# Stack rows regrouped, with the first two head pairs of batch 0 placed by TensorE permutation matmuls through four borrowed PSUM banks

A Trainium2 kernel in raw Bass, reviewed for correctness before it was run.

## The reference

~~~python
import numpy as np
import jax
import jax.numpy as jnp
def _softmax(x, axis=-1):
    return jax.nn.softmax(x, axis=axis)
def _gelu(x):
    return jax.nn.gelu(x, approximate=True)
def _silu(x):
    return jax.nn.silu(x)
def _sigmoid(x):
    return jax.nn.sigmoid(x)
def _layernorm(x, axis=-1, eps=1e-05):
    m = jnp.mean(x, axis=axis, keepdims=True)
    v = jnp.var(x, axis=axis, keepdims=True)
    return (x - m) / jnp.sqrt(v + eps)
def _scatter_add(tgt, idx, src, axis=0):
    return tgt.at[idx].add(src)
def _segment_sum(src, seg, n):
    return jax.ops.segment_sum(src, seg, n)
kernel_name = 'mk_adaln_d1_jaxref_r8_5af3c6'
def setup_inputs(seed: int=0):
    np.random.seed(seed)
    _w = jnp.asarray
    def _L0_attn_setup():
        import jax, jax.numpy as jnp
        import numpy as np
        B, T, D_MODEL, N_HEADS = (2, 256, 128, 16)
        key = jax.random.key(seed)
        ks = jax.random.split(key, 5)
        w_scale = 0.02
        return {'x': jax.random.normal(ks[0], (B, T, D_MODEL), jnp.float32), 'Wq': jax.random.normal(ks[1], (D_MODEL, D_MODEL), jnp.float32) * w_scale, 'Wk': jax.random.normal(ks[2], (D_MODEL, D_MODEL), jnp.float32) * w_scale, 'Wv': jax.random.normal(ks[3], (D_MODEL, D_MODEL), jnp.float32) * w_scale, 'Wo': jax.random.normal(ks[4], (D_MODEL, D_MODEL), jnp.float32) * w_scale}
    _L0_attn_in = _L0_attn_setup()
    def _L0_ffn_setup():
        import jax, jax.numpy as jnp
        import numpy as np
        B, S, H, E = (2, 1024, 128, 8)
        SCALE = 0.5
        key = jax.random.key(seed)
        k1, k2 = jax.random.split(key)
        x = jax.random.normal(k1, (B, S, H), dtype=jnp.float32)
        gate_w = jax.random.normal(k2, (E, H), dtype=jnp.float32) * 0.02
        coeff = SCALE * (1.0 + 0.05 * jnp.arange(E, dtype=jnp.float32))
        expert_w = coeff[:, None, None] * jnp.eye(H, dtype=jnp.float32)
        return {'x': x, 'gate_w': gate_w, 'expert_w': expert_w}
    _L0_ffn_in = _L0_ffn_setup()
    _L0_c = _w((lambda *s: np.random.randn(*s).astype(np.float32) * 0.05)(4, 128))
    _L0_wmod = _w((lambda *s: np.random.randn(*s).astype(np.float32) * 0.05)(128, 6 * 128) * 128 ** (-0.5))
    _d = {'L0_attn_x': _L0_attn_in['x'], 'L0_attn_Wq': _L0_attn_in['Wq'], 'L0_attn_Wk': _L0_attn_in['Wk'], 'L0_attn_Wv': _L0_attn_in['Wv'], 'L0_attn_Wo': _L0_attn_in['Wo'], 'L0_ffn_gate_w': _L0_ffn_in['gate_w'], 'L0_ffn_expert_w': _L0_ffn_in['expert_w'], 'L0_c': _L0_c, 'L0_wmod': _L0_wmod}
    _x0 = _d['L0_attn_x']
    _d['L0_attn_x'] = jax.random.normal(jax.random.fold_in(jax.random.key(seed), 1), (4, 512, 128), dtype=_x0.dtype)
    del _x0
    return _d
def reference(L0_attn_x, L0_attn_Wq, L0_attn_Wk, L0_attn_Wv, L0_attn_Wo, L0_ffn_gate_w, L0_ffn_expert_w, L0_c, L0_wmod):
    def _L0_attn_ref(x, Wq, Wk, Wv, Wo):
        import jax, jax.numpy as jnp
        import numpy as np
        B, T, D_MODEL, N_HEADS = (2, 256, 128, 16)
        Bv, Tv, _ = x.shape
        H = N_HEADS
        D = D_MODEL // H
        q = (x @ Wq.T).reshape(Bv, Tv, H, D).transpose(0, 2, 1, 3)
        k = (x @ Wk.T).reshape(Bv, Tv, H, D).transpose(0, 2, 1, 3)
        v = (x @ Wv.T).reshape(Bv, Tv, H, D).transpose(0, 2, 1, 3)
        scale = jnp.sqrt(jnp.asarray(D, jnp.float32))
        scores = jnp.einsum('bhqd,bhkd->bhqk', q, k) / scale
        slopes = jnp.asarray([2.0 ** (-8.0 * h / H) for h in range(1, H + 1)], jnp.float32)
        pos = jnp.arange(Tv)
        dist = jnp.abs(pos[None, :] - pos[:, None]).astype(jnp.float32)
        bias = -dist[None, :, :] * slopes[:, None, None]
        causal_mask = jnp.triu(jnp.ones((Tv, Tv), dtype=bool), 1)
        bias = jnp.where(causal_mask[None, :, :], -jnp.inf, bias)
        scores = scores + bias[None]
        attn = jax.nn.softmax(scores, axis=-1)
        out = jnp.einsum('bhqk,bhkd->bhqd', attn, v)
        out = out.transpose(0, 2, 1, 3).reshape(Bv, Tv, D_MODEL)
        return out @ Wo.T
    def _L0_ffn_ref(x, gate_w, expert_w):
        import jax, jax.numpy as jnp
        import numpy as np
        B, S, H, E = (2, 1024, 128, 8)
        SCALE = 0.5
        scores = jnp.einsum('bsh,eh->bse', x, gate_w)
        chosen = jnp.argmax(scores, axis=-1)
        onehot = jax.nn.one_hot(chosen, gate_w.shape[0], dtype=x.dtype)
        expert_out = jnp.einsum('bsh,efh->bsef', x, expert_w)
        return x + jnp.einsum('bsef,bse->bsf', expert_out, onehot)
    x = L0_attn_x
    mod = (_silu(L0_c) @ L0_wmod).reshape(L0_c.shape[0], 6, 1, -1)
    sa, ca, ga, sb, cb, gb = (mod[:, 0], mod[:, 1], mod[:, 2], mod[:, 3], mod[:, 4], mod[:, 5])
    ga = (2 * (ga >= 0) - 1) * jnp.maximum(jnp.abs(ga), 0.25)
    gb = (2 * (gb >= 0) - 1) * jnp.maximum(jnp.abs(gb), 0.25)
    h = _layernorm(x, axis=-1) * (1 + ca) + sa
    x = x + ga * _L0_attn_ref(h, L0_attn_Wq, L0_attn_Wk, L0_attn_Wv, L0_attn_Wo)
    h = _layernorm(x, axis=-1) * (1 + cb) + sb
    x = x + gb * _L0_ffn_ref(h, L0_ffn_gate_w, L0_ffn_expert_w)
    return x
_drawn_inputs = setup_inputs
def setup_inputs(seed=0):
    import zlib
    import numpy as np
    out = dict(_drawn_inputs(seed))
    spreads = {}
    factors = {'L0_attn_Wq': 8.0,
     'L0_attn_Wk': 8.0,
     'L0_attn_Wv': 8.0,
     'L0_attn_Wo': 8.0,
     'L0_ffn_gate_w': 4.057}
    for name, (base, spread) in spreads.items():
        noise = np.random.default_rng([zlib.crc32(name.encode()), seed]).standard_normal(out[name].shape)
        drawn = base * np.exp(spread * noise) if base else spread * noise
        out[name] = jnp.asarray(drawn.astype(out[name].dtype))
    for name, factor in factors.items():
        out[name] = (out[name] * factor).astype(out[name].dtype)
    return out
~~~

## The kernel before

This version passed the check below.

Parts that the change does not touch are left out, as marked.

~~~python
import concourse.bass as bass
from concourse import mybir
from contextlib import ExitStack
def adaln_block(nc, x, wqT, wkT, wvT, woT, gwT, ewT, cT, wmod, qbias, kbias, kones, qmask, kmask, ident, identb, causal,
                order, out):
    f32, bf16, i32 = mybir.dt.float32, mybir.dt.bfloat16, mybir.dt.int32
    ALU, ACT, AX = mybir.AluOpType, mybir.ActivationFunctionType, mybir.AxisListType
    B, T, D = x.shape
    H = 16
    DH = D // H
    E = gwT.shape[1]
    TT = T // 128
    PAIRS = H // 2
    QUADS = H // 4
    NP = B * PAIRS
    EPS = 1e-5
    R_PROD, R_HEAD = 6, 54
    R_MAX = 2 * R_HEAD
    R_MASK = R_MAX + 4
    R_END = R_MASK + 7
    QPART = [0, 1, 2, 0, 1, 0]
    KPART = [2, 1, 0, 1, 0, 0]
    NPROD = len(QPART)
    RUNS = [(0, 3), (3, 2), (5, 1)]
    MAX_AT = 1
    LAG = 4
    AB, BB = 3, 2
    PW = 1280
    BSTEP = [[(t, t, 128, 128 * t) for t in range(TT)],
             [(0, 1, 384, 0), (2, 3, 128, 384)],
             [(1, 2, 256, 0)]]
    ASTEP = [[(3, 512, 0)], [(2, 384, 0), (0, 128, 384)], [(1, 256, 0)]]
    WIDTH = [512, 512, 256]
    P_AT = [0, 512, 1024]
    SIDE = {(7, 2): [("norm2", 1)], (0, 0): [("gate", 2)], (0, 2): [("gate_onehot", 2)],
            (2, 0): [("norm1", -1)], (2, 2): [("query", -1)], (3, 2): [("key", -1)], (4, 2): [("value", -1)],
            (5, 2): [("attn", 1)], (6, 1): [("outproj", 1)],
            (7, 0): [("expert_back", 2)]}
    FEED = {(3, 0): 0, (3, 1): 1, (3, 2): 2, (4, 1): 3, (4, 2): 4, (5, 1): 5, (5, 2): 6, (6, 1): 7}
    FEED_LAST = {(3, 1): 0, (3, 2): 1, (4, 1): 2, (4, 2): 3, (6, 0): 4, (6, 2): 5, (7, 0): 6, (7, 1): 7}
    BY_POOL = {(b, e) for b in range(B - 1) for e in ([4, 7] if b < B - 2 else [4, 5, 6, 7])}
    MASKS = [[(b, e) for b in range(B - 1) for e in range(E) if ((b, e) in BY_POOL) == pool] for pool in (False, True)]
    STORE, FETCH = {(3, 2): 0, (4, 2): 1}, {(4, 0): 0, (5, 0): 1}
    LAST = 8 * (B + 1) + 7 + 1
    VALUES = [[(0, 1, 256, 512)], [(0, 3, 128, 768), (2, 3, 128, 896)], [(1, 2, 256, 1024)],
              [(0, 0, 128, 0), (1, 1, 128, 128)], [(2, 2, 128, 256), (3, 3, 128, 384)]]
    LAST_VALUE = (len(VALUES) - 1, VALUES[-1][-1][0])
    def value_step(g, k):
        u, step = divmod(3 * (g - LAG - 1) + k - 2, 6)
        return (u, step) if 0 <= u < NP // 2 and step < len(VALUES) else None
    def feed(g, k, early=0):
        g, k = divmod(3 * g + k + early, 3)
        b = g // 8 - 2
        e = (FEED_LAST if b == B - 2 else FEED).get((g % 8, k))
# ... lines 55 to 72 left out
    PLACES = [(-1, 0)] + [(g, k) for g in range(LAST) for k in range(3)]
    BY_DVE = {"heads_back", "outproj", "gate", "expert_back"}
    USES = [t for p in PLACES for t in tasks(*p)]
    USE = {t: n for n, t in enumerate(USES)}
    def emptied(n):
        dve = sum(name in BY_DVE for name, _ in USES[:n])
        return dve, n - dve
    def by_dve(name, n):
        return emptied(USE[name, n] + 1)[0]
    def by_act(name, n):
        return emptied(USE[name, n] + 1)[1]
    NORMS = [("norm1", 0)]
    for g in range(LAST):
        for k in range(3):
            if g % 8 == 0 and k == 1 and g // 8 + 1 < B:
                NORMS.append(("norm1", g // 8 + 1))
            NORMS += [("norm2", b) for name, b in tasks(g, k) if name == "outproj"]
    ctx = ExitStack()
    with ctx:
        def sb(name, shape, dt=f32):
            return ctx.enter_context(nc.sbuf_tensor(name, shape, dt))
        def pb(name):
            return ctx.enter_context(nc.psum_tensor(name, [128, 512], f32))
        def sem(name):
            return ctx.enter_context(nc.semaphore(name))
        wq_sb, wk_sb, wv_sb, wo_sb = (sb(n, [D, D]) for n in ("wq_sb", "wk_sb", "wv_sb", "wo_sb"))
        gw_sb = sb("gw_sb", [D, E])
        ew_in = sb("ew_in", [D, E, D])
        ew_sb = sb("ew_sb", [D, E, D])
        wmod_sb = sb("wmod_sb", [D, 6 * D])
        ident_sb = sb("ident_sb", [128, 128])
        identb_sb = sb("identb_sb", [128, 128], bf16)
        causal_sb = sb("causal_sb", [128, 512])
        order_sb = sb("order_sb", [128, E])
        c_sb, c_exp, c_silu = sb("c_sb", [D, B]), sb("c_exp", [D, B]), sb("c_silu", [D, B])
        mod_sb = sb("mod_sb", [D, 6, B])
        gates = sb("gates", [D, 2, B])
        gate_sign, gate_size = sb("gate_sign", [D, 2, B]), sb("gate_size", [D, 2, B])
        x_sb = sb("x_sb", [128, B, TT, D])
        stats = sb("stats", [128, TT, 6])
        meanvar = sb("meanvar", [128, TT, 2])
        var_eps = sb("var_eps", [128, TT])
        half_bits = sb("half_bits", [128, TT], i32)
        rstd = sb("rstd", [128, TT])
        newton = sb("newton", [128, TT])
        normed = sb("normed", [128, TT, D])
        hT = sb("hT", [D, T])
        proj = sb("proj", [128, 2, T])
        rest = sb("rest", [128, 2, T])
        parts = sb("parts", [128, 2, 3, T], bf16)
        q_stack = [sb(f"q_stack{i}", [128, PAIRS * T], bf16) for i in range(2)]
        k_stack = [sb(f"k_stack{i}", [128, 2 * PAIRS * T], bf16) for i in range(2)]
        v_aug = sb("v_aug", [128, 2, TT, H, 32])
        scored = sb("scored", [128, 4, 512], bf16)
# ... lines 127 to 142 left out
        rank = sb("rank", [128, TT, E])
        onehot = sb("onehot", [128, TT, E], bf16)
        onehotT = sb("onehotT", [E, T], bf16)
        chosen = sb("chosen", [128, E, T], bf16)
        masked = sb("masked", [D, 4, T])
        result = sb("result", [128, TT, D])
        scratch = nc.dram_tensor("parts_scratch", [B, 2, 128, NPROD, T], bf16).ap()
        onehot_dram = nc.dram_tensor("onehot_scratch", [B, E, T], bf16).ap()
        a_bank = [pb(f"a_bank{i}") for i in range(AB)]
        b_bank = [pb(f"b_bank{i}") for i in range(BB)]
        v_bank = pb("v_bank")
        e_bank = pb("e_bank")
        side = pb("side")
        def key_bank(b):
            return side if b else a_bank[0]
        ALL_BANKS = a_bank + b_bank + [v_bank, e_bank, side]
        loaded_x = sem("loaded_x")
        loaded_c = sem("loaded_c")
        loaded_ident = sem("loaded_ident")
        loaded_mod = sem("loaded_mod")
        loaded_attn = sem("loaded_attn")
        loaded_causal = sem("loaded_causal")
        loaded_w = sem("loaded_w")
        loaded_rows = [sem(f"loaded_rows{i}") for i in range(2)]
        v_cleared = sem("v_cleared")
        k_cleared = [sem(f"k_cleared{i}") for i in range(2)]
        experts_ready = sem("experts_ready")
        silu_exp = sem("silu_exp")
        silu_done = sem("silu_done")
        mod_summed = sem("mod_summed")
        mod_copied = sem("mod_copied")
        mod_ready = sem("mod_ready")
        gates_ready = sem("gates_ready")
        gate_rows = sem("gate_rows")
        wo_ready = sem("wo_ready")
# ... lines 178 to 185 left out
        side_by_act = sem("side_by_act")
        parts_done = [sem(f"parts_done{i}") for i in range(2)]
        parts_stored = [sem(f"parts_stored{i}") for i in range(2)]
        stacked = [sem(f"stacked{i}") for i in range(2)]
        a_filled = sem("a_filled")
        a_emptied = sem("a_emptied")
# ... lines 192 to 208 left out
        LOADED_ATTN, LOADED_W = 16 * 3, 16 * 6
        block = ctx.enter_context(nc.Block())
        def masked_count(b, e):
            pool = (b, e) in BY_POOL
            n = MASKS[pool].index((b, e))
            return (masked_by_pool if pool else masked_by_dve), n + 1, n % 2 + 2 * pool
        def fed_before(b, e):
            mine = MASKS[(b, e) in BY_POOL]
            n = mine.index((b, e)) - 2
            return 0 if n < 0 else E * mine[n][0] + mine[n][1] + 1
        @block.sync
        def _(sp):
            sp.dma_start(x_sb[:, 0, :, :], x[0].rearrange("(t p) d -> p t d", p=128)).then_inc(loaded_x, 16)
            sp.dma_start(c_sb[:, :], cT).then_inc(loaded_c, 16)
            sp.dma_start(ident_sb[:, :], ident).then_inc(loaded_ident, 16)
            sp.dma_start(wmod_sb[:, :], wmod).then_inc(loaded_mod, 16)
            for dst, src in ((wq_sb[:, :], wqT), (wk_sb[:, :], wkT), (wv_sb[:, :], wvT)):
                sp.dma_start(dst, src).then_inc(loaded_attn, 16)
            def rows(i):
                sp.wait_ge(k_cleared[i], 1)
                W = PAIRS * T
                for par in range(2):
                    at = R_HEAD * par
                    sp.dma_start(q_stack[i][at:at + R_PROD, :], qbias[par]).then_inc(loaded_rows[i], 16)
                    sp.dma_start(k_stack[i][at:at + R_PROD, W * par:W * par + W], kbias[par])\
                      .then_inc(loaded_rows[i], 16)
                    at = R_MAX + 2 * par
                    sp.dma_start(k_stack[i][at:at + 2, W * par:W * par + W], kones).then_inc(loaded_rows[i], 16)
                sp.dma_start(q_stack[i][R_MASK:R_END, :], qmask).then_inc(loaded_rows[i], 16)
                sp.dma_start(k_stack[i][R_MASK:R_END, :], kmask).then_inc(loaded_rows[i], 16)
            def store_parts(b, s):
                sp.wait_ge(parts_done[s], b + 1)
                for first, n in RUNS:
                    have = (2 - KPART[first]) if s else QPART[first]
                    sp.dma_start(scratch[b, s, :, first:first + n, :],
                                 parts[:, s, have:have + n, :]).then_inc(parts_stored[s], 16)
            def fetch_parts(b, s):
                st = (q_stack if s == 0 else k_stack)[b % 2]
                if b >= 2:
                    sp.wait_ge(b_filled, 3 * PAIRS * 2 * (b - 1))
                sp.wait_ge(parts_stored[s], 16 * len(RUNS) * (b + 1))
                for par in range(2):
                    at = R_HEAD * par + R_PROD
                    cols = slice(PAIRS * T * par, PAIRS * T * (par + 1)) if s else slice(0, PAIRS * T)
                    src = scratch[b, s, 64 * par:64 * par + 64]
                    sp.dma_start(st[at:at + DH * NPROD, cols].rearrange("r (j t) -> r j t", j=PAIRS),
                                 src.rearrange("(j d) n t -> (d n) j t", d=DH))\
                      .then_inc(stacked[b % 2], 16)
            sp.dma_start(causal_sb[:, :], causal).then_inc(loaded_causal, 16)
            rows(0)
            for dst, src in ((identb_sb[:, :], identb), (wo_sb[:, :], woT), (gw_sb[:, :], gwT), (order_sb[:, :], order),
                             (x_sb[:, 1:B, :, :], x[1:B].rearrange("b (t p) d -> p b t d", p=128)),
                             (ew_in[:, :, :], ewT)):
                sp.dma_start(dst, src).then_inc(loaded_w, 16)
            rows(1)
            store_parts(0, 0)
            store_parts(0, 1)
            fetch_parts(0, 0)
            fetch_parts(0, 1)
            for g, k in PLACES:
                if 0 <= g // 8 + 1 < B and g >= 0:
                    if (g % 8, k) in STORE:
                        store_parts(g // 8 + 1, STORE[g % 8, k])
                    if (g % 8, k) in FETCH:
                        fetch_parts(g // 8 + 1, FETCH[g % 8, k])
                if (g % 8, k) == (1, 0) and 0 <= g // 8 - 2 < B - 1:
                    n = g // 8 - 2
                    sp.wait_ge(onehot_stored, 16 * (n + 1))
# ... lines 277 to 281 left out
                for name, n in tasks(g, k):
                    if name == "maxima":
                        sp.wait_ge(side_by_act, by_act(name, n))
                        for c in range(4):
                            pair = (4 * n + c) // 2 % PAIRS
                            at = R_MAX + 2 * (c % 2)
                            dst = q_stack[n // QUADS % 2][at:at + 2, pair * T:(pair + 1) * T]
                            sp.dma_start(dst, maxT[2 * c:2 * c + 2, n % 2, :]).then_inc(max_rows[n % 2], 16)
# ... lines 290 to 292 left out
                    if name == "expert_back":
                        sp.wait_ge(side_by_dve, by_dve(name, n))
                        sp.dma_start(out[n].rearrange("(t p) d -> p t d", p=128), result[:, :, :]).then_inc(stored, 16)
            for first in range(0, TT, 2):
                sp.wait_ge(selected, 4 * TT + 4 * first + 8)
                sp.dma_start(out[B - 1].rearrange("(t p) d -> p t d", p=128)[:, first:first + 2, :],
                             result[:, first:first + 2, :]).then_inc(stored, 16)
            sp.wait_ge(stored, 16 * (B + 1))
        @block.gpsimd
        def _(pool):
            steps = [0]
# ... lines 304 to 307 left out
            def newton_steps(n):
                pool.wait_ge(rsqrt_begun, n)
                for step in range(3):
                    link(nc.gpsimd.tensor_tensor(newton[:, :], rstd[:, :], rstd[:, :], ALU.mult))
                    link(nc.gpsimd.tensor_tensor(newton[:, :], newton[:, :], var_eps[:, :], ALU.mult))
                    link(nc.gpsimd.tensor_scalar(newton[:, :], newton[:, :], -0.5, 1.5, ALU.mult, ALU.add))
                    last = nc.gpsimd.tensor_tensor(rstd[:, :], rstd[:, :], newton[:, :], ALU.mult)
                    if step < 2:
                        link(last)
                last.then_inc(rstd_ready, 1)
            def split(s, b):
                pool.wait_ge(side_by_act, by_act("key" if s else "query", b))
                part = [parts[:, s, 2 - n if s else n, :] for n in range(3)]
                nc.gpsimd.tensor_tensor(part[1], proj[:, s, :], part[0], ALU.subtract)
                link(nc.gpsimd.tensor_tensor(rest[:, s, :], proj[:, s, :], part[0], ALU.subtract))
                nc.gpsimd.tensor_tensor(part[2], rest[:, s, :], part[1], ALU.subtract).then_inc(parts_done[s], 1)
            nc.gpsimd.memset(k_stack[0][:, :].bitcast(f32), 0.0).then_inc(k_cleared[0], 1)
            norms = 1
            nc.gpsimd.memset(k_stack[1][:, :].bitcast(f32), 0.0).then_inc(k_cleared[1], 1)
            nc.gpsimd.memset(v_aug[:, :, :, :, :], 0.0).then_inc(v_cleared, 1)
            pool.wait_ge(v_cleared, 1)
            nc.gpsimd.memset(v_aug[:, :, :, :, DH:DH + 1], 1.0).then_inc(v_cleared, 1)
            pool.wait_ge(loaded_w, LOADED_W)
            pool.wait_ge(loaded_ident, 16)
            nc.gpsimd.tensor_tensor(ew_sb[:, :, :], ew_in[:, :, :],
                                    ident_sb[:, :].unsqueeze(1).broadcast_to([128, E, 128]), ALU.add)\
                .then_inc(experts_ready, 1)
            for g in range(LAST):
                for k in range(3):
                    if k == 0 and 0 <= g - LAG < NP:
                        pair = g - LAG
                        for par in range(2):
                            pool.wait_ge(b_emptied, 6 * pair + par + 1)
                            diag = probs[:, pair // 2 % 2, 2 * (pair % 2) + par, 0:512]\
                                .rearrange("p (t q) -> p t q", t=TT)
                            nc.gpsimd.affine_select(out=diag, in_=diag, compare_op=ALU.is_ge, fill=0.0, base=0,
                                                    pattern=[[0, TT], [1, 128]], channel_multiplier=-1)\
                                .then_inc(zeroed, 1)
                    if g % 8 == 0 and k == 1 and g // 8 + 1 < B:
                        newton_steps(norms)
                        norms += 1
                    if feed(g, k, 1) and feed(g, k, 1) in BY_POOL:
                        b, e = feed(g, k, 1)
                        count, value, at = masked_count(b, e)
                        pool.wait_ge(chosen_ready, 16 * (b + 1))
                        pool.wait_ge(side_by_act, by_act("norm2", b))
                        if fed_before(b, e):
                            pool.wait_ge(experts_fed, fed_before(b, e))
                        nc.gpsimd.tensor_tensor(masked[:, at, :], h2T[:, b % 2, :], chosen[:, e, :], ALU.mult)\
                            .then_inc(masked_by_pool, 1)
                    for name, b in tasks(g, k):
# ... lines 359 to 366 left out
        def _(pe):
            def fill(task):
# ... lines 369 to 371 left out
                if act:
                    pe.wait_ge(side_by_act, act)
            def turned(dst, src, idn, n=TT):
                for t in range(n):
                    last = nc.tensor.transpose(dst[:, 128 * t:128 * t + 128], src(t), idn)
# ... lines 377 to 388 left out
            def task(name, n):
# ... lines 390 to 418 left out
                if name == "outproj":
# ... lines 420 to 422 left out
                    for t in range(TT):
                        last = nc.tensor.matmul(side[:, 128 * t:128 * t + 128], attnT[:, 128 * t:128 * t + 128],
                                                wo_gated[:, n, :], start=True, stop=True)
                if name == "gate":
                    pe.wait_ge(side_by_act, by_act("norm2", n))
                    for t in range(TT):
                        last = nc.tensor.matmul(side[:, E * t:E * t + E], h2T[:, n % 2, 128 * t:128 * t + 128],
                                                gw_sb[:, :], start=True, stop=True)
                if name == "gate_onehot":
                    pe.wait_ge(onehot_ready, n + 1)
                    last = turned(side[0:E, 0:256].bitcast(bf16), lambda t: onehot[:, t, :], identb_sb[:, :])
                if name == "expert_back":
                    pe.wait_ge(e_emptied, n + 1)
                    last = turned(side, lambda t: backT[:, 128 * t:128 * t + 128], ident_sb[:, :])
                last.then_inc(side_filled, 1)
            def pass_a(g, k, par):
                if not 0 <= g < NP:
                    return
                b, pair = divmod(g, PAIRS)
                if pair == 0 and k == 0:
                    pe.wait_ge(stacked[b % 2], 16 * 4 * (b // 2 + 1))
                    pe.wait_ge(loaded_rows[b % 2], 16 * 8)
                n = 6 * g + 2 * k + par
                if n >= AB:
                    pe.wait_ge(a_emptied, n - AB + 1)
                k_at = (PAIRS * par + pair) * T
                for t, keys, at in ASTEP[k]:
                    q0 = pair * T + 128 * t
                    last = nc.tensor.matmul(a_bank[n % AB][:, at:at + keys], q_stack[b % 2][0:R_MAX, q0:q0 + 128],
                                            k_stack[b % 2][0:R_MAX, k_at:k_at + keys], start=True, stop=True)
                last.then_inc(a_filled, 1)
            def pass_b(g, k, par):
                if not 0 <= g < NP:
                    return
                b, pair = divmod(g, PAIRS)
                if k == 0 and g % 2 == 0:
                    pe.wait_ge(max_rows[g // 2 % 2], 64 * (g // 4 + 1))
                n = 6 * g + 2 * k + par
                if n >= BB:
                    pe.wait_ge(b_emptied, n - BB + 1)
                rows = slice(0, R_END if k == 0 else R_MASK)
                for kt, qt, cols, at in BSTEP[k]:
                    q0, k0 = pair * T + 128 * qt, (PAIRS * par + pair) * T + 128 * kt
                    last = nc.tensor.matmul(b_bank[n % BB][:, at:at + cols], k_stack[b % 2][rows, k0:k0 + 128],
                                            q_stack[b % 2][rows, q0:q0 + cols], start=True, stop=True)
                last.then_inc(b_filled, 1)
            def values(u, step):
                b, quad = divmod(u, QUADS)
                if step == 0:
                    pe.wait_ge(b_emptied, 12 * u + 10)
                    pe.wait_ge(side_by_act, by_act("value", b))
                    if u >= 1:
                        pe.wait_ge(v_emptied, u)
                    else:
                        pe.wait_ge(wo_ready, 1)
                if step == 2:
                    pe.wait_ge(b_emptied, 12 * (u + 1))
                if step == 3:
                    pe.wait_ge(zeroed, 4 * (u + 1))
                for kt, qt, cols, at in VALUES[step]:
                    for c in range(4):
                        last = nc.tensor.matmul(v_bank[32 * c:32 * c + 32, 128 * qt:128 * qt + cols],
                                                v_aug[:, b % 2, kt, 4 * quad + c, :],
                                                probs[:, u % 2, c, at:at + cols],
                                                start=(step == 0), stop=((step, kt) == LAST_VALUE),
                                                tile_position=(0, 32 * c))
                if step == len(VALUES) - 1:
                    last.then_inc(v_filled, 1)
            pe.wait_ge(loaded_mod, 16)
            pe.wait_ge(silu_done, 1)
            for j in range(6):
                last = nc.tensor.matmul(e_bank[:, B * j:B * j + B], wmod_sb[:, D * j:D * j + D], c_silu[:, :],
                                        start=True, stop=True)
            last.then_inc(mod_summed, 1)
            pe.wait_ge(loaded_ident, 16)
            for g, k in PLACES:
                here = tasks(g, k)
                if (g, k) == (0, 0):
                    pe.wait_ge(gates_ready, 1)
                    for i, b, dst in [(0, b, v_bank[:, D * b:D * b + D]) for b in range(B)] + \
                            [(1, B - 1, e_bank[:, D:2 * D])]:
                        last = nc.tensor.matmul(dst, gates[:, i, b:b + 1].broadcast_to([D, 128]), ident_sb[:, :],
                                                start=True, stop=True)
                    last.then_inc(gate_rows, 1)
                pass_b(g - LAG, k, 0)
                pass_a(g, k, 0)
                if value_step(g, k):
                    values(*value_step(g, k))
                pass_b(g - LAG, k, 1)
                pass_a(g, k, 1)
                for name, n in here:
                    task(name, n)
                if feed(g, k):
                    b, e = feed(g, k)
                    feed_expert(e, b)
            pe.wait_ge(ew_ready, 1)
            for i in range(2 * TT):
# ... lines 520 to 527 left out
                if i == AB + BB + 2:
                    pe.wait_ge(side_by_dve, by_dve("expert_back", B - 2))
                half, t = divmod(i, TT)
                nc.tensor.matmul(ALL_BANKS[i][:, :], h2T[:, (B - 1) % 2, 128 * t:128 * t + 128],
                                 ew_gated[:, 4 * half:4 * half + 4, :].rearrange("p e d -> p (e d)"),
                                 start=True, stop=True).then_inc(all_filled, 1)
        @block.scalar
        def _(act):
            def task(name, n):
                if name in BY_DVE:
                    return
                act.wait_ge(side_filled, USE[name, n] + 1)
                if name == "norm1":
                    if n == 0:
                        act.wait_ge(mod_ready, 1)
                    ins = nc.scalar.activation(hT[:, :], side[:, :], ACT.Identity, bias=mod_sb[:, 0, n:n + 1],
                                               scale=mod_sb[:, 1, n:n + 1])
                if name in ("query", "key"):
                    s = int(name == "key")
                    if n >= 1:
                        act.wait_ge(parts_done[s], n)
                        act.wait_ge(parts_stored[s], 16 * len(RUNS) * n)
                    scale = 1.0 if s else float(DH) ** -0.5
                    bank = key_bank(n) if s else side
                    nc.scalar.activation(proj[:, s, :], bank[:, :], ACT.Copy, scale=scale)
                    ins = nc.scalar.activation(parts[:, s, 2 if s else 0, :], bank[:, :], ACT.Copy, scale=scale)
                if name == "value":
                    act.wait_ge(v_cleared, 2)
                    if n >= 2:
                        act.wait_ge(v_filled, QUADS * (n - 1))
                    ins = nc.scalar.activation(v_aug[:, n % 2, :, :, 0:DH],
                                               side[:, :].rearrange("p (t h d) -> p t h d", t=TT, h=H), ACT.Copy)
                if name == "maxima":
                    if n >= 2:
                        act.wait_ge(max_rows[n % 2], 64 * (n // 2))
                    ins = nc.scalar.activation(maxT[:, n % 2, :], side[0:8, 0:256].bitcast(bf16), ACT.Copy)
                if name == "attn":
                    ins = nc.scalar.activation(attnT[:, :], side[:, :], ACT.Copy)
                if name == "norm2":
                    if n >= 2:
                        act.wait_ge(experts_fed, E * (n - 1))
                    ins = nc.scalar.activation(h2T[:, n % 2, :], side[:, :], ACT.Identity, bias=mod_sb[:, 3, n:n + 1],
                                               scale=mod_sb[:, 4, n:n + 1])
                if name == "gate_onehot":
                    if n >= 1:
                        act.wait_ge(onehot_stored, 16 * n)
                    ins = nc.scalar.activation(onehotT[:, :], side[0:E, 0:256].bitcast(bf16), ACT.Copy)
                ins.then_inc(side_by_act, 1)
            def exps(g, k):
                u = g // 2
                for par in range(2):
                    n = 6 * g + 2 * k + par
                    act.wait_ge(b_filled, n + 1)
                    if u >= 2 and g % 2 == 0 and k == 0 and par == 0:
                        act.wait_ge(v_filled, u - 1)
                    nc.scalar.activation(probs[:, u % 2, 2 * (g % 2) + par, P_AT[k]:P_AT[k] + WIDTH[k]],
                                         b_bank[n % BB][:, 0:WIDTH[k]], ACT.Exp).then_inc(b_emptied, 1)
            act.wait_ge(loaded_c, 16)
            nc.scalar.activation(c_exp[:, :], c_sb[:, :], ACT.Exp, scale=-1.0).then_inc(silu_exp, 1)
            act.wait_ge(mod_summed, 1)
            nc.scalar.activation(mod_sb[:, :, :], e_bank[:, 0:6 * B].rearrange("p (j b) -> p j b", j=6), ACT.Copy)\
                .then_inc(mod_copied, 1)
            for g, k in PLACES:
                if 0 <= g - LAG < NP:
                    exps(g - LAG, k)
                if value_step(g, k) and value_step(g, k)[1] == len(VALUES) - 1:
                    u = value_step(g, k)[0]
                    act.wait_ge(v_filled, u + 1)
                    if u >= 1:
                        act.wait_ge(side_by_dve, by_dve("heads_back", u - 1))
                    nc.scalar.activation(headsT[:, :], v_bank[:, :], ACT.Copy).then_inc(v_emptied, 1)
                for name, n in tasks(g, k):
                    task(name, n)
                if feed(g, k) and feed(g, k)[1] == E - 1:
                    b = feed(g, k)[0]
                    act.wait_ge(experts_fed, E * (b + 1))
                    nc.scalar.activation(backT[:, :], e_bank[:, :], ACT.Copy, scale=gates[:, 1, b:b + 1])\
                        .then_inc(e_emptied, 1)
        @block.vector
        def _(dve):
            steps = [0]
            def link(ins):
                steps[0] += 1
                ins.then_inc(dve_step, 1)
                dve.wait_ge(dve_step, steps[0])
            def begin_norm(n, src):
                if n >= 1:
                    dve.wait_ge(norm_done, n)
                for t in range(TT):
                    last = nc.vector.bn_stats(stats[:, t, :], src[:, t, :])
                link(last)
                for t in range(TT):
# ... lines 620 to 630 left out
                for step in range(3):
# ... lines 632 to 634 left out
                    link(nc.vector.scalar_tensor_tensor(out=rstd[:, :], in0=newton[:, :], scalar=1.5, in1=rstd[:, :],
                                                        op0=ALU.add, op1=ALU.mult))
            def end_norm(n, src):
                if 0 < n < len(NORMS) - 1:
                    dve.wait_ge(rstd_ready, n)
# ... lines 640 to 720 left out
            for s, name in ((0, "query"), (1, "key")):
# ... lines 722 to 724 left out
                link(nc.vector.tensor_copy(part[1], rest[:, s, :]))
                nc.vector.tensor_tensor(part[2], rest[:, s, :], part[1], ALU.subtract).then_inc(parts_done[s], 1)
            dve.wait_ge(loaded_causal, 16)
            norms = 1
# ... lines 729 to 766 left out
            for half in range(2):
                for first in range(0, TT, 2):
                    dve.wait_ge(all_filled, TT * half + first + 2)
                    for e in range(4):
                        for t in (first, first + 1):
                            if done > 1:
                                dve.wait_ge(selected, done - 1)
                            before = x1[:, (B - 1) % 2, t, :] if half == 0 and e == 0 else result[:, t, :]
                            nc.vector.scalar_tensor_tensor(
                                out=result[:, t, :], in0=ALL_BANKS[TT * half + t][:, D * e:D * e + D],
                                scalar=choice[:, t, 4 * half + e:4 * half + e + 1], in1=before,
                                op0=ALU.mult, op1=ALU.add).then_inc(selected, 1)
                            done += 1
def constants(B=4, T=512, H=16, E=8):
    import numpy as np
    def bf(v):
        return np.asarray(v).astype(np.dtype("bfloat16"))
    PAIRS = H // 2
    pos = bf(np.arange(T) - T // 2)
    block = np.arange(T) % 128 // 16
    qbias, kbias = bf(np.zeros((2, 6, PAIRS, T))), bf(np.zeros((2, 6, PAIRS, T)))
    for par in range(2):
        for pair in range(PAIRS):
            left = np.float32(2.0 ** (-8.0 * (2 * pair + par + 1) / H))
            for n in range(3):
                part = bf(left)
                left = np.float32(left - np.float32(part))
                qbias[par, 2 * n, pair] = part
                qbias[par, 2 * n + 1, pair] = pos
                kbias[par, 2 * n, pair] = pos
                kbias[par, 2 * n + 1, pair] = -part
    steps = np.arange(1, 8)[:, None]
    qmask = bf(np.tile(block[None, :] < steps, (1, PAIRS)))
    kmask = bf(np.tile(np.where(block[None, :] == steps, -16384.0, 0.0), (1, 2 * PAIRS)))
    causal = np.zeros((128, T), np.float32)
    causal[:, T - 128:] = np.where(np.arange(128)[None, :] > np.arange(128)[:, None], -1e30, 0.0)
    return {"qbias": qbias.reshape(2, 6, -1), "kbias": kbias.reshape(2, 6, -1), "kones": bf(np.ones((2, PAIRS * T))),
            "qmask": qmask, "kmask": kmask,
            "ident": np.eye(128, dtype=np.float32), "identb": bf(np.eye(128)), "causal": causal,
            "order": np.tile(np.arange(E, 0, -1, dtype=np.float32), (128, 1))}
def kernel(L0_attn_x, L0_attn_Wq, L0_attn_Wk, L0_attn_Wv, L0_attn_Wo, L0_ffn_gate_w, L0_ffn_expert_w, L0_c, L0_wmod):
    import numpy as np
    import concourse.bacc as bacc
    from concourse import mybir as mb
    from concourse.bass_utils import run_bass_kernel_spmd
    feature = np.array([(2 * pair + par) * 8 + d for par in range(2) for pair in range(8) for d in range(8)])
    arrays = {
        "x": L0_attn_x,
        "wqT": L0_attn_Wq[feature].T,
        "wkT": L0_attn_Wk[feature].T,
        "wvT": L0_attn_Wv.T,
        "woT": L0_attn_Wo.T,
        "gwT": L0_ffn_gate_w.T,
        "ewT": L0_ffn_expert_w.transpose(2, 0, 1),
        "cT": L0_c.T,
        "wmod": L0_wmod,
    }
    arrays = {k: np.ascontiguousarray(v) for k, v in {**arrays, **constants()}.items()}
    nc = bacc.Bacc("TRN2", target_bir_lowering=False, num_devices=1)
    args = [nc.dram_tensor(k, a.shape, mb.dt.from_np(a.dtype), kind="ExternalInput").ap() for k, a in arrays.items()]
    out = nc.dram_tensor("out", L0_attn_x.shape, mb.dt.float32, kind="ExternalOutput").ap()
    adaln_block(nc, *args, out)
    r = run_bass_kernel_spmd(nc, [arrays], core_ids=[0])
    return r.results[0]["out"]
~~~

## The change

Pass A of batch 0 had to wait until the split q and k parts had gone through a DRAM scratch and back. The first two head pairs are now put into `q_stack[0]` and `k_stack[0]` on chip: 0/1 matrices in `place_sb` permute `parts` into PSUM, and ScalarE copies the result to the stacks, while the other pairs still come by DMA. The rows are regrouped so that the 96 product rows of both heads come first, followed by bias, maxima and mask rows. This lets one 96-partition copy fill a column block and lets constant rows load in three DMAs that need no memset. The gate-row matmuls move from place (0, 0) to (1, 0), because their banks are borrowed for the placement.

~~~diff
--- before.py
+++ after.py
@@ -1,8 +1,8 @@
 import concourse.bass as bass
 from concourse import mybir
 from contextlib import ExitStack
-def adaln_block(nc, x, wqT, wkT, wvT, woT, gwT, ewT, cT, wmod, qbias, kbias, kones, qmask, kmask, ident, identb, causal,
+def adaln_block(nc, x, wqT, wkT, wvT, woT, gwT, ewT, cT, wmod, qbias, qmask, krows, place, ident, identb, causal,
                 order, out):
     f32, bf16, i32 = mybir.dt.float32, mybir.dt.bfloat16, mybir.dt.int32
     ALU, ACT, AX = mybir.AluOpType, mybir.ActivationFunctionType, mybir.AxisListType
     B, T, D = x.shape
@@ -13,12 +13,14 @@
     PAIRS = H // 2
     QUADS = H // 4
     NP = B * PAIRS
     EPS = 1e-5
-    R_PROD, R_HEAD = 6, 54
-    R_MAX = 2 * R_HEAD
+    R_HEAD = 48
+    R_BIAS = 2 * R_HEAD
+    R_MAX = R_BIAS + 12
     R_MASK = R_MAX + 4
     R_END = R_MASK + 7
+    EARLY = 2
     QPART = [0, 1, 2, 0, 1, 0]
     KPART = [2, 1, 0, 1, 0, 0]
     NPROD = len(QPART)
     RUNS = [(0, 3), (3, 2), (5, 1)]
@@ -103,8 +105,9 @@
         ident_sb = sb("ident_sb", [128, 128])
         identb_sb = sb("identb_sb", [128, 128], bf16)
         causal_sb = sb("causal_sb", [128, 512])
         order_sb = sb("order_sb", [128, E])
+        place_sb = sb("place_sb", [128, EARLY, 3, 3, R_BIAS], bf16)
         c_sb, c_exp, c_silu = sb("c_sb", [D, B]), sb("c_exp", [D, B]), sb("c_silu", [D, B])
         mod_sb = sb("mod_sb", [D, 6, B])
         gates = sb("gates", [D, 2, B])
         gate_sign, gate_size = sb("gate_sign", [D, 2, B]), sb("gate_size", [D, 2, B])
@@ -154,12 +157,16 @@
         e_bank = pb("e_bank")
         side = pb("side")
         def key_bank(b):
             return side if b else a_bank[0]
+        PLACE_BANKS = b_bank + [v_bank, e_bank]
         ALL_BANKS = a_bank + b_bank + [v_bank, e_bank, side]
         loaded_x = sem("loaded_x")
         loaded_c = sem("loaded_c")
         loaded_ident = sem("loaded_ident")
+        loaded_place = sem("loaded_place")
+        placed = sem("placed")
+        placed_by_act = sem("placed_by_act")
         loaded_mod = sem("loaded_mod")
         loaded_attn = sem("loaded_attn")
         loaded_causal = sem("loaded_causal")
         loaded_w = sem("loaded_w")
@@ -223,20 +230,13 @@
             sp.dma_start(ident_sb[:, :], ident).then_inc(loaded_ident, 16)
             sp.dma_start(wmod_sb[:, :], wmod).then_inc(loaded_mod, 16)
             for dst, src in ((wq_sb[:, :], wqT), (wk_sb[:, :], wkT), (wv_sb[:, :], wvT)):
                 sp.dma_start(dst, src).then_inc(loaded_attn, 16)
+            sp.dma_start(place_sb[:, :, :, :, :], place).then_inc(loaded_place, 16)
             def rows(i):
-                sp.wait_ge(k_cleared[i], 1)
-                W = PAIRS * T
-                for par in range(2):
-                    at = R_HEAD * par
-                    sp.dma_start(q_stack[i][at:at + R_PROD, :], qbias[par]).then_inc(loaded_rows[i], 16)
-                    sp.dma_start(k_stack[i][at:at + R_PROD, W * par:W * par + W], kbias[par])\
-                      .then_inc(loaded_rows[i], 16)
-                    at = R_MAX + 2 * par
-                    sp.dma_start(k_stack[i][at:at + 2, W * par:W * par + W], kones).then_inc(loaded_rows[i], 16)
+                sp.dma_start(q_stack[i][R_BIAS:R_MAX, :], qbias).then_inc(loaded_rows[i], 16)
                 sp.dma_start(q_stack[i][R_MASK:R_END, :], qmask).then_inc(loaded_rows[i], 16)
-                sp.dma_start(k_stack[i][R_MASK:R_END, :], kmask).then_inc(loaded_rows[i], 16)
+                sp.dma_start(k_stack[i][R_BIAS:R_END, :], krows).then_inc(loaded_rows[i], 16)
             def store_parts(b, s):
                 sp.wait_ge(parts_done[s], b + 1)
                 for first, n in RUNS:
                     have = (2 - KPART[first]) if s else QPART[first]
@@ -246,14 +246,16 @@
                 st = (q_stack if s == 0 else k_stack)[b % 2]
                 if b >= 2:
                     sp.wait_ge(b_filled, 3 * PAIRS * 2 * (b - 1))
                 sp.wait_ge(parts_stored[s], 16 * len(RUNS) * (b + 1))
+                if s == 1 and b < 2:
+                    sp.wait_ge(k_cleared[b], 1)
+                first = EARLY if b == 0 else 0
                 for par in range(2):
-                    at = R_HEAD * par + R_PROD
-                    cols = slice(PAIRS * T * par, PAIRS * T * (par + 1)) if s else slice(0, PAIRS * T)
-                    src = scratch[b, s, 64 * par:64 * par + 64]
-                    sp.dma_start(st[at:at + DH * NPROD, cols].rearrange("r (j t) -> r j t", j=PAIRS),
-                                 src.rearrange("(j d) n t -> (d n) j t", d=DH))\
+                    at, base = R_HEAD * par, PAIRS * T * par * s
+                    src = scratch[b, s, 64 * par + DH * first:64 * par + 64]
+                    sp.dma_start(st[at:at + R_HEAD, base + first * T:base + PAIRS * T]
+                                 .rearrange("r (j t) -> r j t", t=T), src.rearrange("(j d) n t -> (d n) j t", d=DH))\
                       .then_inc(stacked[b % 2], 16)
             sp.dma_start(causal_sb[:, :], causal).then_inc(loaded_causal, 16)
             rows(0)
             for dst, src in ((identb_sb[:, :], identb), (wo_sb[:, :], woT), (gw_sb[:, :], gwT), (order_sb[:, :], order),
@@ -320,11 +322,11 @@
                 part = [parts[:, s, 2 - n if s else n, :] for n in range(3)]
                 nc.gpsimd.tensor_tensor(part[1], proj[:, s, :], part[0], ALU.subtract)
                 link(nc.gpsimd.tensor_tensor(rest[:, s, :], proj[:, s, :], part[0], ALU.subtract))
                 nc.gpsimd.tensor_tensor(part[2], rest[:, s, :], part[1], ALU.subtract).then_inc(parts_done[s], 1)
-            nc.gpsimd.memset(k_stack[0][:, :].bitcast(f32), 0.0).then_inc(k_cleared[0], 1)
+            nc.gpsimd.memset(k_stack[0][0:R_BIAS, :].bitcast(f32), 0.0).then_inc(k_cleared[0], 1)
             norms = 1
-            nc.gpsimd.memset(k_stack[1][:, :].bitcast(f32), 0.0).then_inc(k_cleared[1], 1)
+            nc.gpsimd.memset(k_stack[1][0:R_BIAS, :].bitcast(f32), 0.0).then_inc(k_cleared[1], 1)
             nc.gpsimd.memset(v_aug[:, :, :, :, :], 0.0).then_inc(v_cleared, 1)
             pool.wait_ge(v_cleared, 1)
             nc.gpsimd.memset(v_aug[:, :, :, :, DH:DH + 1], 1.0).then_inc(v_cleared, 1)
             pool.wait_ge(loaded_w, LOADED_W)
@@ -438,11 +440,15 @@
             def pass_a(g, k, par):
                 if not 0 <= g < NP:
                     return
                 b, pair = divmod(g, PAIRS)
-                if pair == 0 and k == 0:
-                    pe.wait_ge(stacked[b % 2], 16 * 4 * (b // 2 + 1))
-                    pe.wait_ge(loaded_rows[b % 2], 16 * 8)
+                if g < EARLY and k == 0:
+                    pe.wait_ge(placed_by_act, 3 * g + 2 + par)
+                if g == EARLY or (g > EARLY and pair == 0):
+                    if k == 0 and par == 0:
+                        pe.wait_ge(stacked[b % 2], 16 * 4 * (b // 2 + 1))
+                if pair == 0 and k == 0 and par == 0:
+                    pe.wait_ge(loaded_rows[b % 2], 16 * 3)
                 n = 6 * g + 2 * k + par
                 if n >= AB:
                     pe.wait_ge(a_emptied, n - AB + 1)
                 k_at = (PAIRS * par + pair) * T
@@ -497,8 +503,22 @@
             pe.wait_ge(loaded_ident, 16)
             for g, k in PLACES:
                 here = tasks(g, k)
                 if (g, k) == (0, 0):
+                    pe.wait_ge(loaded_place, 16)
+                    pe.wait_ge(parts_done[0], 1)
+                    for i in range(3 * EARLY):
+                        pair, which = divmod(i, 3)
+                        if i == 1:
+                            pe.wait_ge(parts_done[1], 1)
+                        if i >= len(PLACE_BANKS):
+                            pe.wait_ge(placed_by_act, i - len(PLACE_BANKS) + 1)
+                        for n in range(3):
+                            last = nc.tensor.matmul(PLACE_BANKS[i % len(PLACE_BANKS)][0:R_BIAS, :],
+                                                    place_sb[:, pair, which, n, :], parts[:, min(which, 1), n, :],
+                                                    start=(n == 0), stop=(n == 2))
+                        last.then_inc(placed, 1)
+                if (g, k) == (1, 0):
                     pe.wait_ge(gates_ready, 1)
                     for i, b, dst in [(0, b, v_bank[:, D * b:D * b + D]) for b in range(B)] + \
                             [(1, B - 1, e_bank[:, D:2 * D])]:
                         last = nc.tensor.matmul(dst, gates[:, i, b:b + 1].broadcast_to([D, 128]), ident_sb[:, :],
@@ -587,8 +607,18 @@
             act.wait_ge(mod_summed, 1)
             nc.scalar.activation(mod_sb[:, :, :], e_bank[:, 0:6 * B].rearrange("p (j b) -> p j b", j=6), ACT.Copy)\
                 .then_inc(mod_copied, 1)
             for g, k in PLACES:
+                if (g, k) == (0, 0):
+                    for i in range(3 * EARLY):
+                        pair, which = divmod(i, 3)
+                        if i == 1:
+                            act.wait_ge(k_cleared[0], 1)
+                        act.wait_ge(placed, i + 1)
+                        stack = k_stack[0] if which else q_stack[0]
+                        at = (max(which - 1, 0) * PAIRS + pair) * T
+                        nc.scalar.activation(stack[0:R_BIAS, at:at + T], PLACE_BANKS[i % len(PLACE_BANKS)][0:R_BIAS, :],
+                                             ACT.Copy).then_inc(placed_by_act, 1)
                 if 0 <= g - LAG < NP:
                     exps(g - LAG, k)
                 if value_step(g, k) and value_step(g, k)[1] == len(VALUES) - 1:
                     u = value_step(g, k)[0]
@@ -799,10 +829,23 @@
     qmask = bf(np.tile(block[None, :] < steps, (1, PAIRS)))
     kmask = bf(np.tile(np.where(block[None, :] == steps, -16384.0, 0.0), (1, 2 * PAIRS)))
     causal = np.zeros((128, T), np.float32)
     causal[:, T - 128:] = np.where(np.arange(128)[None, :] > np.arange(128)[:, None], -1e30, 0.0)
-    return {"qbias": qbias.reshape(2, 6, -1), "kbias": kbias.reshape(2, 6, -1), "kones": bf(np.ones((2, PAIRS * T))),
-            "qmask": qmask, "kmask": kmask,
+    half = PAIRS * T
+    krows = bf(np.zeros((23, 2 * half)))
+    for par in range(2):
+        krows[6 * par:6 * par + 6, half * par:half * par + half] = kbias[par].reshape(6, -1)
+        krows[12 + 2 * par:14 + 2 * par, half * par:half * par + half] = bf(1.0)
+    krows[16:] = kmask
+    place = np.zeros((128, 2, 3, 3, 96), np.float32)
+    for pair in range(2):
+        for par in range(2):
+            for d in range(8):
+                for n, (qpart, kpart) in enumerate(zip([0, 1, 2, 0, 1, 0], [2, 1, 0, 1, 0, 0])):
+                    feature, row = 64 * par + 8 * pair + d, 48 * par + 6 * d + n
+                    place[feature, pair, 0, qpart, row] = 1.0
+                    place[feature, pair, 1 + par, 2 - kpart, row] = 1.0
+    return {"qbias": qbias.reshape(12, -1), "qmask": qmask, "krows": krows, "place": bf(place),
             "ident": np.eye(128, dtype=np.float32), "identb": bf(np.eye(128)), "causal": causal,
             "order": np.tile(np.arange(E, 0, -1, dtype=np.float32), (128, 1))}
 def kernel(L0_attn_x, L0_attn_Wq, L0_attn_Wk, L0_attn_Wv, L0_attn_Wo, L0_ffn_gate_w, L0_ffn_expert_w, L0_c, L0_wmod):
     import numpy as np
~~~

## The check

The check is the build for the chip, then a run in the instruction-level simulator with its race detector on. The run must end, and the outputs must be finite and agree with the reference within bounds. The ways it can end:

A. it passes
B. a data race: two accesses to the same memory (SBUF, PSUM or DRAM) that nothing orders, a PSUM bank conflict among them
C. a semaphore race: a wait that different increments can meet, or an increment or clear that is not ordered with a wait and can change what the wait sees
D. deadlock or hang: instructions wait on each other for ever, whether the build finds the cycle, the simulator stops, or the run times out
E. NaN or inf turns up in an output or on the way
F. wrong values: finite, but they differ from the reference by more than the check allows
G. a read of memory that was never written or still holds another tile's data, or an access out of bounds
H. the build refuses the kernel: no space, an operand or instruction that the hardware rules do not allow, or a check of the builder such as low-precision accumulation
I. the chip stops the program with an error

## The review, before the run

**Layout.** The rows are products 0–95, bias 96–107, maxima 108–111 and mask 112–118. `krows` has 23 rows, which is `R_END - R_BIAS` = 119 − 96. Its ones sit at 12 + 2·par, which lands on `R_MAX + 2*par`. The dictionary order of `constants()` matches the new signature.

**Permutation.** `row = 48 * par + 6 * d + n` equals the `(d n)` order of `fetch_parts`. The part indices `qpart` and `2 - kpart` match `store_parts`. Each output row selects one bf16 value times 1.0, so the bf16 copy is exact. The k placements write zeros in the other head's rows, as the memset did.

**Fetch.** For b = 0 the source has 48 features, hence 6 pairs, and the destination columns are pairs 2–7. These are disjoint from ScalarE's blocks. `k_cleared[b]` is awaited before the k fetch, and ScalarE awaits `k_cleared[0]` before i = 1. The memset covers rows 0–95 and `krows` covers rows 96–118, so they need no order.

**Counts.**
- `loaded_rows` gets 3·16 = 48, and the wait is `16 * 3`.
- `stacked` gets 64 per batch, awaited at g = 2, 8, 16 and 24.
- `placed` and `placed_by_act` both reach 6.
- `pass_a` waits for 2 and 3 at g = 0, and for 5 and 6 at g = 1. These are the right blocks.

**Reuse of `parts`.** ScalarE has waited for `placed` ≥ 6 before it writes batch 1's first part. The Pool split follows `side_by_act`. Both are safe.

**`a_bank[0]`, the key bank of batch 0.** PE now waits for `parts_done[1]`, which follows ScalarE's key copies. It is safe.

**Placement banks.** `PLACE_BANKS = b_bank + [v_bank, e_bank]`, so i = 0…5 use b0, b1, v, e, b0, b1.
- First write into `e_bank` after the modulation copy: ordered through `parts_done[0]`, since ScalarE's query copy comes later in its queue.
- i = 4 and i = 5 wait for `placed_by_act` ≥ 1 and ≥ 2, so b0 and b1 have been read.
- `pass_b` reuses b0 and b1 at g = 4, after `pass_a(1, 0, 1)` has seen 6.
- `v_bank` (i = 2) is free once `placed_by_act` ≥ 3.
- `e_bank` (i = 3) is free only once `placed_by_act` ≥ 4.

**The least trustworthy place** is the gate-row block under `if (g, k) == (1, 0):`. It writes `v_bank` and `e_bank[:, D:2*D]` after only `pe.wait_ge(gates_ready, 1)`. The largest `placed_by_act` that PE has awaited by then is 3, from `pass_a(0, 0, 1)`: `3 * g + 2 + par`. That covers `v_bank` but not ScalarE's fourth copy, which reads `PLACE_BANKS[3][0:R_BIAS, :]`, all 512 columns of `e_bank`. The wait for 5 sits in `pass_a(1, 0, 0)`, which is issued after the gate matmuls.

An indirect order does not appear:
- `gates_ready` depends on the modulation vector, not on the placement.
- The `a_emptied` waits of n = 3…5 come from VectorE emptying score banks, which in the visible code needs nothing from ScalarE's fourth copy.
- No valid `SIDE` entry falls in g = 0, since `gate` and `gate_onehot` there belong to batch −2. No `side_by_act` wait after the copies intervenes.

So a ScalarE read of partitions 0–95, columns 128–255, and a PE write of the same bytes are unordered. By the clock ScalarE is probably done, but nothing enforces it. The Trainium skill's PSUM page says two engines on the same bank and quadrant at once collide and must be guarded by a semaphore. A race detector that follows semaphores should report this pair.

**Other risks.** If VectorE awaited `gate_rows` before emptying a_bank n = 2, moving the block to (1, 0) would deadlock. That code is not shown, and `wo_ready` is first needed at (5, 2), so a later wait is likely. `place_sb` adds 3456 bytes per partition, which should fit. The five-dimensional DMA is contiguous on both sides.

A 0.19, B 0.67, C 0.02, D 0.05, E 0.01, F 0.02, G 0.01, H 0.03, I 0.00

Forecast: B

## The result

The version failed with a data race.

~~~text
PsumBankConflict: PSUM bank conflict (core 0): PE WRITE(e_bank) and the earlier Activation READ(e_bank) both use PSUM bank 6, partitions 0-31, and nothing orders them: the earlier instruction is Activation instruction #12 and engine PE is only synchronized with Activation instructions through #11. Two engines may not access one 2048-byte PSUM bank within the same 32-partition quadrant at the same time, reads included and whether or not their bytes overlap (here partitions 0-95 on Activation and 0-127 on PE): the bank is one single-ported RAM per partition and the hardware does not arbitrate. On trn2 the NEFF runs to completion and NRT reports TRAINIUM_NC_ERROR_TYPE_PSUM_COLLISION (NRT_EXEC_COMPLETED_WITH_ERR, code 1004), a colliding read can return corrupted data and a colliding Activation or DVE write is mostly dropped; measured for every pairing of a PE write, an Activation read or write and a DVE read or write in one block, clean across quadrants and across banks. Order the two with a semaphore wait, or put them on different banks. (neuron-cc's scheduler fences such pairs, in a pass concourse does not run; Tile serializes the accesses to each PSUM bank.)
Prior Instruction I-2893 : ACT Activation wait:S[placed]>=4 out=[dt.bfloat16@q_stack0_set+512:[[4096, 96], [1, 512]]] in=[dt.float32@e_bank_set:[[512, 96], [1, 512]], 0, 1, 0] func=ActivationFunctionType.Copy  update:S[placed_by_act]++1
Current Instruction I-654 :  PE Matmult out=[dt.float32@e_bank_set+128:[[512, 128], [1, 128]]] in=[dt.float32@ident_sb_set:[[128, 128], [1, 128]], dt.float32@gates_set+7:[[8, 128], [0, 128]]] start_tensor_calc=True stop_tensor_calc=True tile_size=(128, 128) tile_position=(0, 0)  update:S[gate_rows]++1
~~~

## The repair

A later version passed the same check. Against the failing version:

~~~diff
--- before.py
+++ after.py
@@ -512,18 +512,19 @@
                             pe.wait_ge(parts_done[1], 1)
                         if i >= len(PLACE_BANKS):
                             pe.wait_ge(placed_by_act, i - len(PLACE_BANKS) + 1)
                         for n in range(3):
                             last = nc.tensor.matmul(PLACE_BANKS[i % len(PLACE_BANKS)][0:R_BIAS, :],
                                                     place_sb[:, pair, which, n, :], parts[:, min(which, 1), n, :],
                                                     start=(n == 0), stop=(n == 2))
                         last.then_inc(placed, 1)
                 if (g, k) == (1, 0):
+                    pe.wait_ge(placed_by_act, 3 * EARLY)
                     pe.wait_ge(gates_ready, 1)
                     for i, b, dst in [(0, b, v_bank[:, D * b:D * b + D]) for b in range(B)] + \
                             [(1, B - 1, e_bank[:, D:2 * D])]:
                         last = nc.tensor.matmul(dst, gates[:, i, b:b + 1].broadcast_to([D, 128]), ident_sb[:, :],
                                                 start=True, stop=True)
                     last.then_inc(gate_rows, 1)
                 pass_b(g - LAG, k, 0)
                 pass_a(g, k, 0)
                 if value_step(g, k):
~~~

## Why

The change lends `e_bank` to the placement and does not return it with a semaphore. `PLACE_BANKS = b_bank + [v_bank, e_bank]` makes trip i = 3 of the placement loop use `e_bank`. PE fills it and increments `placed` to 4. ScalarE waits `act.wait_ge(placed, i + 1)`, copies `PLACE_BANKS[...][0:R_BIAS, :]` into `q_stack[0]`, and increments `placed_by_act` to 4.

The next PE writer of that bank is the gate-row block, which the change moved to `if (g, k) == (1, 0):`. Its last matmul has i = 1 and b = B − 1 = 3, and writes `e_bank[:, D:2 * D]`. The block waits only for `gates_ready`, which the placement copies do not raise.

The message identifies both instructions.
- The ScalarE one waits for `S[placed]>=4`, reads `e_bank` on 96 partitions and 512 columns, and writes `q_stack0_set+512`. That is i = 3: pair 1, `which` 0, column 1·T = 512.
- The PE one writes `e_bank_set+128`, reads `gates_set+7` (1·4 + 3) and updates `gate_rows`. That is the last matmul of the gate-row block.

"Only synchronized with Activation instructions through #11" also follows from the waits:
- Inside the placement loop PE waits for `placed_by_act` ≥ 1 at i = 4 and ≥ 2 at i = 5.
- In `pass_a` at g = 0, k = 0 it waits for `3 * g + 2 + par`, which is 2 and then 3.
- The next such wait, for 5, is in `pass_a` at g = 1. PE reaches that call after the gate-row block.

So PE knows of three copies when it writes. The third copy (i = 2) is the last one covered, and the fourth is the flagged #12. Three copies are enough for `v_bank`, which held i = 2. They are one short for `e_bank`.

ScalarE's read covers partitions 0–95 and the matmul writes 0–127, so they share three quadrants of the bank. The message names the first. Here the bytes overlap as well: the matmul's columns 128–255 lie inside the 512 that ScalarE reads.

The repair adds one line at the head of the block: `pe.wait_ge(placed_by_act, 3 * EARLY)`. It waits for 6, so all six copies have completed, the fourth among them, before the block writes either borrowed bank. This is a true ordering and cures the fault; nothing is merely hidden from the checker.

It cannot form a cycle with the copies. All six placement groups precede it in PE's stream at (0, 0), and the only `placed_by_act` waits inside them are for copies 1 and 2. PE would wait for the same value 6 a little later, in `pass_a` at g = 1, par = 1.

A wait for 4 would be enough for `e_bank` by the count above (not run). The unchanged `gates_ready` wait serves the operand `gates` and plays no part in the fault.

The repaired version differs by this line alone and passed, so the failing version held no other fault that the check finds, unless this line removes that one too. The evidence does not show whether the two accesses overlapped in simulated time, nor whether the output would have been wrong had the detector been off.

## On a chip

The code leaves the pair unordered on a chip too. If the accesses met, the PSUM page of the Trainium skill says the run ends with status 1004 and the colliding read mostly gets wrong data; and if PE came first, the copy would put gate rows into pair 1's block of `q_stack[0]`. Whether they would meet in time is not shown, since PE also waits on `a_emptied` between the two places.

## The review in hindsight

The review forecast B and named the very pair. The deciding step was to count what PE had awaited, separately for each borrowed bank: "The largest `placed_by_act` that PE has awaited by then is 3". It set that against `e_bank` being free only at 4. It then looked for an indirect order through `gates_ready`, `a_emptied` and `side_by_act` and found none, which the message's "only synchronized with Activation instructions through #11" bears out.

One remark rests on nothing printed: "By the clock ScalarE is probably done". No timing was shown, and the verdict did not need it. The deadlock it kept open for the moved block is closed by the repair, which leaves the block at (1, 0) and passes.

## What to carry to other kernels

When a change borrows a PSUM bank for a new step, list the bank's next writer and count, bank by bank, which value of the reader's semaphore that writer has already awaited. A wait that frees one borrowed bank may be one increment short for the next, as 3 freed `v_bank` here and `e_bank` needed 4. A wait that comes later in the same engine's stream does not protect an earlier write. Moving a block later in program order does not replace a semaphore wait, because program order on one engine does not order another engine.
